# A change to a kernel

A Trainium2 kernel in raw Bass. Each change is traced through the code before it is run; then its result is given, and at the end why.

## The inputs

The reference program's inputs, by name, type and shape:

~~~text
x: float32 [16, 256, 2048]
ctx_4096: float32 [16, 256, 2048]
L0_xattn_Wq: float32 [512, 256]
L0_xattn_Wk: float32 [512, 256]
L0_xattn_Wv: float32 [512, 256]
L0_xattn_Wo: float32 [256, 512]
L0_xattn_bo: float32 [256]
L0_xattn_g: float32 [1, 256, 1]
L0_ffn_gate_w: float32 [8, 2048]
L0_ffn_lora_A: float32 [8, 64, 2048]
L0_ffn_lora_B: float32 [8, 2048, 64]
~~~

## The kernel

This version passes the check below. Parts that the changes do not touch are left out, as marked.

~~~python
from contextlib import ExitStack
import concourse.bass as bass
from concourse import mybir
F32, F16, BF16, U32 = mybir.dt.float32, mybir.dt.float16, mybir.dt.bfloat16, mybir.dt.uint32
ALU = mybir.AluOpType
ACT = mybir.ActivationFunctionType
X = mybir.AxisListType.X
P = 128
HI, LO = 0, 1
HEADS, DH, E_N = 8, 64, 8
S_Z = 2.0**8
S_W = 2.0**6
S_C = 2.0**4
S_K = 2.0**12
S_M = 2.0**8
S_Q = 2.0**10
S_H = 2.0**5
LN_EPS = 1e-5
NORM_FLOOR = 1e-12
RING = [5, 0, 4, 3]
Q_RING = [3, 0, 4]
PAIR = [1, 2]
GATE_BANK = RING[1]
KC_BANK = [4, 5]
M_BANK = 5
KT_LAG = 7
Q_LAG = 4
class Turn:
    def __init__(self, reg, off):
        self.reg, self.off = reg, off
    def at(self, per, k):
        const = self.off * per + k
        return const if self.reg is None else self.reg * per + const
    @property
    def index(self):
        return self.off if self.reg is None else self.reg + self.off
    @property
    def next(self):
        return Turn(self.reg, self.off + 1)
def build(nc, x, ctx, wqT, wkT, wvT, woT, bo, g, gateT, aT, bT, out):
    B, DIM, N = x.shape
    HID = HEADS * DH
    CC = DIM // P
    HC = HID // P
    NB = N // 512
    NT = N // P
    KTILES = HC * NB
    GROUPS = NT // 2
# ... lines 49 to 53 left out
    with es:
        def sb(name, shape, dt):
            return es.enter_context(nc.sbuf_tensor(name, shape, dt))
        def sem(name):
            return es.enter_context(nc.semaphore(name))
        wq = sb("wq", [P, 2, CC, HID], F16)
        wk = sb("wk", [P, 2, CC, HID], F16)
        wv = sb("wv", [P, 2, CC, HID], F16)
        wo = sb("wo", [P, 2, HC, DIM], F16)
        wa = sb("wa", [P, 2, NT, HID], F16)
        wb = sb("wb", [P, 2, HC, N], F16)
        wg = sb("wg", [P, NT, 2 * E_N], F16)
        wg_raw = sb("wg_raw", [P, NT, E_N], F32)
        ones = sb("ones", [P, P], F32)
        ident = sb("ident", [P, P], F32)
        ident16 = sb("ident16", [P, P], F16)
        minus1 = sb("minus1", [P, P], BF16)
        pairmask = sb("pairmask", [P, P], F32)
        experts = sb("experts", [P, E_N], F32)
        minus_half = sb("minus_half", [P, 512], F32)
        bo_c = sb("bo_c", [P, CC], F32)
        g_c = sb("g_c", [P, CC], F32)
        stage = sb("stage", [P, CC, N], F32)
        xres = sb("xres", [P, CC, N], F32)
        opnd = sb("opnd", [P, 2, CC, N], F16)
        ct_m = sb("ct_m", [P, 2 * NT * DIM], F16)
        yz = sb("yz", [P, CC, N], F32)
        zt = sb("zt", [P, 2 * 2 * 512], F16)
        kq = sb("kq", [P, 2, NT * HID], F16)
        ke = sb("ke", [P, 8, 512], F32)
        kmx = sb("kmx", [P, HC, NB], F32)
        nkm = sb("nkm", [P, HC], F32)
        ksum = sb("ksum", [P, HC], F32)
        krcp = sb("krcp", [P, HC], F32)
        qmx = sb("qmx", [P, 4, HEADS], BF16)
        qsum = sb("qsum", [P, 4, HEADS], F32)
        qrcp = sb("qrcp", [P, 4, HEADS], F32)
# ... lines 91 to 113 left out
        sq = ke[:, :, :].rearrange("p (b o) n -> p b o n", o=2)
# ... lines 115 to 122 left out
        hw = yz[:, 0, 0:CC * HID].rearrange("p (t d) -> p t d", t=CC)
        raw_w = wa[:, HI, :, :].rearrange("p n d -> p (n d)").bitcast(F32).rearrange("p (w n) -> p w n", w=4)
        raw_a = wb[:, :, :, :].rearrange("p h j n -> p (h j n)").bitcast(F32)
        raw_b = [yz[:, :, :].rearrange("p c n -> p (c n)"), xres[:, :, :].rearrange("p c n -> p (c n)")]
        ps = es.enter_context(nc.psum_tensor("ps", [P, 6, 512], F32))
        tp = es.enter_context(nc.psum_tensor("tp", [P, 2, 512], F32))
        w_in = [sem(f"w_in{i}") for i in range(4)]
        a_in, b_in, s_in = sem("a_in"), [sem("b_in0"), sem("b_in1")], sem("s_in")
        w_hi, w_lo = sem("w_hi"), sem("w_lo")
        consts, consts2, consts3 = sem("consts"), sem("consts2"), sem("consts3")
        ctx_in = [sem("ctx_in0"), sem("ctx_in1")]
        x_in = [sem("x_in0"), sem("x_in1")]
        res_in = [sem("res_in0"), sem("res_in1")]
# ... lines 136 to 140 left out
        ct_ready, ct_done = sem("ct_ready"), sem("ct_done")
        kt_ready, kt_hi, kt_done = sem("kt_ready"), sem("kt_hi"), sem("kt_done")
# ... lines 143 to 146 left out
        kr_done = sem("kr_done")
        m_ready, m_read, m_hi, m_split = sem("m_ready"), sem("m_read"), sem("m_hi"), sem("m_split")
        q_ready, q_max, q_sub, q_exp = sem("q_ready"), sem("q_max"), sem("q_sub"), sem("q_exp")
        q_sum, q_rcp, q_nrm = sem("q_sum"), sem("q_rcp"), sem("q_nrm")
        qt_ready, qt_hi, qt_done = sem("qt_ready"), sem("qt_hi"), sem("qt_done")
        out_ready, out_y, out_used = sem("out_ready"), sem("out_y"), sem("out_used")
        sqs_ready, ss_ready, ss_used = sem("sqs_ready"), sem("ss_ready"), sem("ss_used")
        r_ready, t_done = sem("r_ready"), sem("t_done")
        x2_done = sem("x2_done")
        st2_done, mv2_done, rs2_done = sem("st2_done"), sem("mv2_done"), sem("rs2_done")
        z2_ready = sem("z2_ready")
        zt_ready, zt_hi, zt_done, zt_used = sem("zt_ready"), sem("zt_hi"), sem("zt_done"), sem("zt_used")
        ha_ready, gate_step, gate_exp = sem("ha_ready"), sem("gate_step"), sem("gate_exp")
        gate_read, hw_done = sem("gate_read"), sem("hw_done")
        ht_ready, ht_hi, ht_done = sem("ht_ready"), sem("ht_hi"), sem("ht_done")
        y_ready, fin_done = sem("y_ready"), sem("fin_done")
        G_STEPS = 15
        block = es.enter_context(nc.Block())
        def turns(eng, body):
            body(Turn(None, 0), None, True)
            with eng.Fori(0, B - 2) as i:
                body(Turn(i, 1), Turn(i, 0), True)
            body(Turn(None, B - 1), Turn(None, B - 2), False)
            body(None, Turn(None, B - 1), False)
        WEIGHTS = [(raw_w[:, i, :], w_in[i], w) for i, w in enumerate((
# ... lines 172 to 181 left out
        W_PARTS, A_PART, B_PARTS = len(WEIGHTS), 5, 4
        @block.sync
        def _(sp):
            def load_ctx(a):
                for c in range(CC):
                    sp.dma_start(stage[:, c, :], c_v[a.index, :, c, :]).then_inc(ctx_in[c], 16)
            def load_x(a):
                for c in range(CC):
                    sp.wait_ge(ctx_split, a.at(2, c + 1))
                    sp.dma_start(stage[:, c, :], x_v[a.index, :, c, :]).then_inc(x_in[c], 16)
            load_ctx(Turn(None, 0))
            for i, w in enumerate((wkT, wqT, wvT, woT)):
                sp.dma_start(raw_w[:, i, :], w).then_inc(w_in[i], 16)
            for dst, src in ((wg_raw[:, :, :], gateT), (bo_c[:, :], bo), (g_c[:, :], g)):
                sp.dma_start(dst, src).then_inc(s_in, 16)
            load_x(Turn(None, 0))
            sp.dma_start(raw_a, aT).then_inc(a_in, 16)
            for i in range(2):
                sp.dma_start(raw_b[i], bT[:, i * 4096:(i + 1) * 4096]).then_inc(b_in[i], 16)
            def body(a, f, more):
                if more:
                    for c in range(CC):
                        sp.wait_ge(z1_split, a.at(2, c + 1))
                        sp.dma_start(stage[:, c, :], c_v[a.next.index, :, c, :]).then_inc(ctx_in[c], 16)
                for c in range(CC):
                    for h in range(2):
                        cols = slice(h * (N // 2), (h + 1) * (N // 2))
                        if f:
                            sp.wait_ge(fin_done, f.at(8, 4 * c + 2 * h + 2))
                            sp.dma_start(o_v[f.index, :, c, cols], xres[:, c, cols]).then_inc(out_done[c][h], 16)
                for c in range(CC):
                    for h in range(2):
                        cols = slice(h * (N // 2), (h + 1) * (N // 2))
                        if f:
                            sp.wait_ge(out_done[c][h], f.at(16, 16))
                        elif c + h == 0:
                            sp.wait_ge(w_lo, W_PARTS)
                        if a:
                            sp.dma_start(xres[:, c, cols], x_v[a.index, :, c, cols]).then_inc(res_in[h], 16)
                if more:
                    load_x(a.next)
            turns(sp, body)
        @block.gpsimd
        def _(pool):
            nc.gpsimd.memset(ident[:, :], 0.0).then_inc(consts, 1)
            nc.gpsimd.memset(ones[:, :], 1.0).then_inc(consts, 1)
            nc.gpsimd.memset(minus_half[:, :], -0.5).then_inc(consts, 1)
            for e in range(E_N):
                nc.gpsimd.memset(experts[:, e:e + 1], float(e)).then_inc(consts, 1)
            pool.wait_ge(consts, 11)
            nc.gpsimd.affine_select(out=ident[:, :], in_=ident[:, :], compare_op=ALU.not_equal, fill=1.0,
                                    base=0, pattern=[[-1, P]], channel_multiplier=1).then_inc(consts, 1)
            def body(a, f, more):
                if f:
                    inverse_norm(f, 3)
                    pool.wait_ge(res_in[1], f.at(32, 32))
                    add_x(f, 2)
                    add_x(f, 3)
                    rstd(f, ve2, rs2, mv2_done, rs2_done)
                if a:
                    rstd(a, ve1, rs1, mv1_done, rs1_done)
                    for i in range(NT):
                        pool.wait_ge(q_rcp, a.at(16, i + 1))
                        e = ke[:, i % 8, :].rearrange("p (h d) -> p h d", h=HEADS)
                        r = qrcp[:, i % 4, :].unsqueeze(2).to_broadcast([P, HEADS, DH])
                        nc.gpsimd.tensor_tensor(e, e, r, ALU.mult).then_inc(q_nrm, 1)
                    inverse_norm(a, 0)
                    inverse_norm(a, 1)
                    pool.wait_ge(res_in[0], a.at(32, 32))
                    add_x(a, 0)
                    inverse_norm(a, 2)
                    add_x(a, 1)
            def rstd(t, ve, rs, mv_done, rs_done):
                pool.wait_ge(mv_done, t.at(3, 3))
                nc.gpsimd.tensor_tensor(rs[:, :], ve[:, :], minus_half[:, 0:CC], ALU.pow).then_inc(rs_done, 1)
            def inverse_norm(t, nb):
                pool.wait_ge(ss_used, t.at(4, nb + 1))
                nc.gpsimd.tensor_tensor(sq[:, nb, 1, :], sq[:, nb, 1, :], minus_half[:, :], ALU.pow).then_inc(r_ready, 1)
            def add_x(t, nb):
                pool.wait_ge(t_done, t.at(8, 2 * nb + 2))
                cols = slice(nb * 512, nb * 512 + 512)
                nc.gpsimd.tensor_tensor(xres[:, :, cols], xres[:, :, cols], yz[:, :, cols],
                                        ALU.add).then_inc(x2_done, 1)
            turns(pool, body)
        @block.scalar
        def _(act):
            def split_ctx(a, c):
                act.wait_ge(ctx_in[c], a.at(16, 16))
                nc.scalar.activation(opnd[:, HI, c, :], stage[:, c, :], ACT.Copy, scale=S_C).then_inc(ctx_hi, 1)
            def split_weight(i):
                raw, landed, parts = WEIGHTS[i]
                act.wait_ge(landed, 48 if landed is s_in else 16)
                if i == A_PART:
                    act.wait_ge(w_lo, A_PART - 1)
                if i >= W_PARTS - B_PARTS:
                    act.wait_ge(w_lo, W_PARTS - B_PARTS)
                nc.scalar.activation(parts[:, HI, :], raw, ACT.Copy, scale=S_W).then_inc(w_hi, 1)
            for c in range(CC):
                split_ctx(Turn(None, 0), c)
            split_weight(0)
            def exp_k(a, j):
                act.wait_ge(k_max, a.at(4, j + 1))
                nc.scalar.activation(kraw[:, j % 2, :], kraw[:, j % 2, :], ACT.Exp, bias=nkm[:, j:j + 1],
                                     accum_out=ksum[:, j:j + 1]).then_inc(k_exp, 1)
            def kt_high(a, kg):
                act.wait_ge(kt_ready, a.at(16, kg + 1))
                j, t = kg // 4, kg % 4
                src = tp[:, kt_bank(kg), :].rearrange("p (n d) -> p n d", n=4)
                nc.scalar.activation(kt[:, HI, 4 * t:4 * t + 4, j * P:(j + 1) * P], src, ACT.Copy,
                                     scale=S_K).then_inc(kt_hi, 1)
            def out_tile(a, i):
                nb, o = i // CC, i % CC
                if i == 0 and a.reg is None and a.off == 0:
                    act.wait_ge(w_lo, W_PARTS)
                act.wait_ge(out_ready, a.at(8, i + 1))
                tile = ps[:, RING[i % 4], :]
                nc.scalar.activation(yz[:, o, nb * 512:nb * 512 + 512], tile, ACT.Identity,
                                     bias=bo_c[:, o:o + 1], scale=DH**-0.5 / (S_M * S_Q)).then_inc(out_y, 1)
                nc.scalar.activation(sq[:, nb, o, :], tile, ACT.Square,
                                     bias=bo_c[:, o:o + 1], scale=DH**-0.5 / (S_M * S_Q)).then_inc(out_used, 1)
            def body(a, f, more):
                for i in range(KTILES if a else 0):
                    if f and i % 4 == 0 and i < 8:
                        act.wait_ge(t_done, f.at(8, 4 + i))
                    act.wait_ge(k_ready, a.at(16, i + 1))
                    nc.scalar.activation(ke[:, i % 8, :], ps[:, RING[i % 4], :], ACT.Copy,
                                         scale=1.0 / (S_C * S_W)).then_inc(k_copied, 1)
                    if i % 4 == 1 and i > 4:
                        exp_k(a, i // 4 - 1)
                    if i % 2:
                        act.wait_ge(ct_ready, a.at(8, i // 2 + 1))
                        src = tp[:, 0, :].bitcast(F16).rearrange("p (h n c) -> p h n c", h=2, n=2)
                        nc.scalar.activation(ct[:, :, i - 1:i + 1, :], src, ACT.Copy).then_inc(ct_done, 1)
                    if i >= KT_LAG:
                        kt_high(a, i - KT_LAG)
                if a:
                    exp_k(a, 3)
                if not f:
                    for i in range(1, A_PART):
                        split_weight(i)
                for gr in range(GROUPS):
                    if f:
                        act.wait_ge(zt_ready, f.at(8, gr + 1))
                        if gr >= 2:
                            act.wait_ge(zt_used, f.at(GROUPS - 1, gr - 1))
                        nc.scalar.activation(z2t[:, gr % 2, HI, :, :], tp[:, 1, :].rearrange("p (n t) -> p n t", n=2),
                                             ACT.Copy, scale=S_Z).then_inc(zt_hi, 1)
                    if a and 9 + gr < KTILES:
                        kt_high(a, 9 + gr)
                if a:
                    act.wait_ge(ct_ready, a.at(8, 8))
                    for c in range(CC):
                        act.wait_ge(z1_f, a.at(2, c + 1))
                        nc.scalar.activation(opnd[:, HI, c, :], stage[:, c, :], ACT.Copy, scale=S_Z).then_inc(z1_hi, 1)
                if not f:
                    for i in range(A_PART, W_PARTS - B_PARTS):
                        split_weight(i)
                if f:
                    act.wait_ge(gate_step, f.at(G_STEPS, G_DIFF))
                    nc.scalar.activation(ge[:, :], gd[:, :], ACT.Exp).then_inc(gate_exp, 1)
                if a:
                    for c in range(CC):
                        act.wait_ge(kc_ready, a.at(2, c + 1))
                        nc.scalar.activation(kc[:, HI, c, :], ps[:, KC_BANK[c], :], ACT.Copy,
                                             scale=1.0 / (S_K * S_C)).then_inc(kc_hi, 1)
# ... lines 347 to 351 left out
                for s in range(1, NT + Q_LAG if a else 0):
                    if s <= NT:
                        act.wait_ge(q_sub, a.at(16, s))
                        nc.scalar.activation(ke[:, (s - 1) % 8, :], ps[:, Q_RING[(s - 1) % 3], :], ACT.Exp,
                                             scale=1.0 / (S_Z * S_W)).then_inc(q_exp, 1)
                    if s == BD_AT:
                        act.wait_ge(bd_f, a.at(1, 1))
                        nc.scalar.activation(bd[:, HI, :], bdf, ACT.Copy).then_inc(bd_hi, 1)
                    if s == M_AT:
                        act.wait_ge(m_read, a.at(4, 4))
                        nc.scalar.activation(mm[:, HI, :, :], mf, ACT.Copy).then_inc(m_hi, 1)
                    if not f and 1 <= s <= B_PARTS:
                        split_weight(W_PARTS - B_PARTS + s - 1)
                    if s >= Q_LAG:
                        i = s - Q_LAG
                        act.wait_ge(qt_ready, a.at(16, i + 1))
                        nc.scalar.activation(qn[:, HI, :, i * P:(i + 1) * P],
                                             tp[:, i % 2, :].rearrange("p (j n) -> p j n", j=HC),
                                             ACT.Copy, scale=S_Q).then_inc(qt_hi, 1)
                    if s > NT:
                        out_tile(a, s - NT - 1)
                for i in range(Q_LAG - 1, 8 if a else 0):
                    out_tile(a, i)
                    if more and i in SPLIT_AT:
                        act.wait_ge(q_ready, a.at(16, 16))
                        split_ctx(a.next, SPLIT_AT.index(i))
            G_DIFF = 7
            turns(act, body)
        @block.vector
        def _(dve):
            def low(out_, raw, scale, high):
                return nc.vector.scalar_tensor_tensor(out=out_, in0=raw, scalar=scale, in1=high,
                                                      op0=ALU.mult, op1=ALU.subtract)
            def split_ctx(a, c):
                dve.wait_ge(ctx_hi, a.at(2, c + 1))
                low(opnd[:, LO, c, :], stage[:, c, :], S_C, opnd[:, HI, c, :]).then_inc(ctx_split, 1)
            def split_weight(i):
                raw, _, parts = WEIGHTS[i]
                dve.wait_ge(w_hi, i + 1)
                low(parts[:, LO, :], raw, S_W, parts[:, HI, :]).then_inc(w_lo, 1)
# ... lines 392 to 398 left out
            dve.wait_ge(consts, 12)
            nc.vector.tensor_copy(ident16[:, :], ident[:, :]).then_inc(consts2, 1)
            nc.vector.tensor_scalar(minus1[:, :], ident[:, :], -1.0, None, ALU.mult).then_inc(consts2, 1)
            dve.wait_ge(consts2, 2)
            dve.wait_ge(consts3, 3)
            def carry():
                nc.vector.memset(carrier[:, :], 0.0)
            def max_k(a, i):
                dve.wait_ge(k_copied, a.at(16, i + 1))
                nc.vector.reduce_max(kmx[:, i // 4, i % 4:i % 4 + 1], ke[:, i % 8, :], X).then_inc(kmx_done, 1)
                if i % 4 == 3:
                    dve.wait_ge(kmx_done, a.at(16, i + 1))
                    nc.vector.tensor_reduce(nkm[:, i // 4:i // 4 + 1], kmx[:, i // 4, :], X, ALU.max,
                                            negate=True).then_inc(k_max, 1)
            def kt_low(a, kg):
                dve.wait_ge(kt_hi, a.at(16, kg + 1))
                j, t = kg // 4, kg % 4
                src = tp[:, kt_bank(kg), :].rearrange("p (n d) -> p n d", n=4)
                where = (slice(4 * t, 4 * t + 4), slice(j * P, (j + 1) * P))
                low(kt[:, LO, where[0], where[1]], src, S_K, kt[:, HI, where[0], where[1]]).then_inc(kt_done, 1)
            def sum_squares(t, nb):
                dve.wait_ge(out_used, t.at(8, 2 * nb + 2))
                nc.vector.tensor_tensor(sq[:, nb, 0, :], sq[:, nb, 0, :], sq[:, nb, 1, :], ALU.add).then_inc(sqs_ready, 1)
            def floor_norm(t, nb):
                dve.wait_ge(ss_ready, t.at(4, nb + 1))
                nc.vector.tensor_scalar(sq[:, nb, 1, :], ps[:, PAIR[nb % 2], :], NORM_FLOOR**2, None,
                                        ALU.max).then_inc(ss_used, 1)
            def scale_y(t, nb):
                dve.wait_ge(r_ready, t.at(4, nb + 1))
                for o in range(CC):
                    y = yz[:, o, nb * 512:nb * 512 + 512]
                    nc.vector.scalar_tensor_tensor(out=y, in0=y, scalar=g_c[:, o:o + 1], in1=sq[:, nb, 1, :],
                                                   op0=ALU.mult, op1=ALU.mult).then_inc(t_done, 1)
            def stats2(f, nb):
                dve.wait_ge(x2_done, f.at(4, nb + 1))
                for o in range(CC):
                    nc.vector.bn_stats(st2[:, o, nb, :], xres[:, o, nb * 512:nb * 512 + 512]).then_inc(st2_done, 1)
            def mean_rstd(t, st_done, st, mv, ve, rs, mv_done, rs_done):
                dve.wait_ge(st_done, t.at(8, 8))
                carry()
                for o in range(CC):
                    nc.vector.bn_aggr(mv[:, o, :], st[:, o, :, :].rearrange("p b s -> p (b s)")).then_inc(mv_done, 1)
                dve.wait_ge(mv_done, t.at(3, 2))
                nc.vector.tensor_scalar(ve[:, :], mv[:, :, 1], LN_EPS, None, ALU.add).then_inc(mv_done, 1)
                dve.wait_ge(rs_done, t.at(1, 1))
            def z2_rows(f, o):
                nc.vector.tensor_scalar(yz[:, o, :], xres[:, o, :], mv2[:, o, 0:1], rs2[:, o:o + 1],
                                        ALU.subtract, ALU.mult).then_inc(z2_ready, 1)
            def gate(f):
                n = [0]
                def step(ins, wait=True):
                    n[0] += 1
                    ins.then_inc(gate_step, 1)
                    if wait:
                        dve.wait_ge(gate_step, f.at(G_STEPS, n[0]))
# ... lines 454 to 480 left out
                        in0=ps[:, PAIR[t], :].rearrange("p (e r) -> p e r", e=E_N), scalar=S_H / (S_Z * S_W),
                        in1=gfull[:, t, :].unsqueeze(2).to_broadcast([P, E_N, DH]),
                        op0=ALU.mult, op1=ALU.mult).then_inc(hw_done, 1)
            def body(a, f, more):
                tail = {}
                if f:
                    tail = {0: [(scale_y, 2)], 1: [(floor_norm, 3), (stats2, 0)], 2: [(stats2, 1)], 3: [(scale_y, 3)],
                            4: [(stats2, 2)], 6: [(stats2, 3)]}
                for i in range(KTILES):
                    if a:
                        max_k(a, i)
                        if i >= KT_LAG:
                            kt_low(a, i - KT_LAG)
# ... lines 494 to 499 left out
                for gr in range(GROUPS):
                    if f:
                        dve.wait_ge(zt_hi, f.at(8, gr + 1))
                        low(z2t[:, gr % 2, LO, :, :], tp[:, 1, :].rearrange("p (n t) -> p n t", n=2), S_Z,
                            z2t[:, gr % 2, HI, :, :]).then_inc(zt_done, 1)
                    if a and 9 + gr < KTILES:
                        kt_low(a, 9 + gr)
# ... lines 507 to 541 left out
                for s in range(NT + Q_LAG + 1):
# ... lines 543 to 584 left out
                    if f and s >= Y_AT + 2 and (s - Y_AT) % 2 == 0 and s < Y_AT + 18:
                        u = (s - Y_AT) // 2 - 1
                        t, nb = u // NB, u % NB
                        dve.wait_ge(y_ready, f.at(8, u + 1))
                        acc = xres[:, t, nb * 512:nb * 512 + 512]
                        nc.vector.scalar_tensor_tensor(out=acc, in0=ps[:, PAIR[u % 2], :], scalar=1.0 / (S_H * S_W),
                                                       in1=acc, op0=ALU.mult, op1=ALU.add).then_inc(fin_done, 1)
                    if a and s == NT + Q_LAG - 1:
                        sum_squares(a, 0)
                for nb in range(1, NB if a else 1):
                    sum_squares(a, nb)
                    floor_norm(a, nb - 1)
                    if nb >= 2:
                        scale_y(a, nb - 2)
                    if more and nb >= 2:
                        split_ctx(a.next, nb - 2)
            turns(dve, body)
        @block.tensor
        def _(pe):
            def mac3(acc, l_hi, l_lo, r_hi, r_lo, first, last):
                nc.tensor.matmul(acc, l_hi, r_hi, start=first, stop=False)
                nc.tensor.matmul(acc, l_hi, r_lo, start=False, stop=False)
                return nc.tensor.matmul(acc, l_lo, r_hi, start=False, stop=last)
            pe.wait_ge(consts2, 2)
            def norms(t, nb):
                pe.wait_ge(sqs_ready, t.at(4, nb + 1))
                nc.tensor.matmul(ps[:, PAIR[nb % 2], :], ones[:, :], sq[:, nb, 0, :],
                                 start=True, stop=True).then_inc(ss_ready, 1)
            def out_tile(a, f, i):
                nb, o = i // CC, i % CC
                if o == 0:
                    pe.wait_ge(qt_done, a.at(16, 4 * nb + 4))
                if i == 0:
                    pe.wait_ge(m_split, a.at(1, 1))
                elif i < 4:
                    pe.wait_ge(q_exp, a.at(16, 13 + i))
                else:
                    pe.wait_ge(out_used, a.at(8, i - 3))
                for j in range(HC):
                    last = mac3(ps[:, RING[i % 4], :], mm[:, HI, j, o * P:(o + 1) * P], mm[:, LO, j, o * P:(o + 1) * P],
                                qn[:, HI, j, nb * 512:nb * 512 + 512], qn[:, LO, j, nb * 512:nb * 512 + 512],
                                j == 0, j == HC - 1)
                last.then_inc(out_ready, 1)
                if o == 1 and nb:
                    if nb == 3:
                        pe.wait_ge(ss_used, a.at(4, 1))
                    elif f:
                        pe.wait_ge(fin_done, f.at(8, 6 + nb))
                    norms(a, nb - 1)
            def kt_blocks(a, kg):
                j, t = kg // 4, kg % 4
                if t == 0:
                    pe.wait_ge(k_exp, a.at(4, j + 1))
                for q in range(4):
                    n = 4 * t + q
                    last = nc.tensor.transpose(tp[:, kt_bank(kg), q * P:(q + 1) * P],
                                               kraw[:, j % 2, n * P:(n + 1) * P], ident[:, :])
                last.then_inc(kt_ready, 1)
            def body(a, f, more):
                for i in range(KTILES if a else 0):
                    j, nb = i // NB, i % NB
                    if i == 0:
# ... lines 647 to 651 left out
                    elif f:
                        pe.wait_ge(out_used, f.at(8, 5 + i))
                    acc = ps[:, RING[i % 4], :]
                    for c in range(CC):
                        last = mac3(acc, wk[:, HI, c, j * P:(j + 1) * P], wk[:, LO, c, j * P:(j + 1) * P],
                                    opnd[:, HI, c, nb * 512:nb * 512 + 512], opnd[:, LO, c, nb * 512:nb * 512 + 512],
                                    c == 0, c == CC - 1)
                    last.then_inc(k_ready, 1)
                    if f and i == 0:
                        pe.wait_ge(ss_used, f.at(4, 2))
                        norms(f, 3)
                    if i % 2:
                        m = i // 2
                        if i - 1 >= KT_LAG:
                            pe.wait_ge(kt_done, a.at(16, i - KT_LAG))
                        elif m:
                            pe.wait_ge(ct_done, a.at(8, m))
                        dst = tp[:, 0, :].bitcast(F16).rearrange("p (h n c) -> p h n c", h=2, n=2)
                        for h in range(2):
                            for q in range(2):
                                for c in range(CC):
                                    n = 2 * m + q
                                    last = nc.tensor.transpose(dst[:, h, q, c * P:(c + 1) * P],
                                                               opnd[:, h, c, n * P:(n + 1) * P], ident16[:, :])
                        last.then_inc(ct_ready, 1)
                    if i >= KT_LAG:
                        kg = i - KT_LAG
                        if i % 2 == 0:
                            pe.wait_ge(ct_done, a.at(8, i // 2))
                        elif kg >= 2:
                            pe.wait_ge(kt_done, a.at(16, kg - 1))
                        kt_blocks(a, kg)
                if f and not a:
                    pe.wait_ge(ss_used, f.at(4, 2))
                    norms(f, 3)
                def z2_blocks(gr):
                    for q in range(2):
                        for t in range(CC):
                            n = 2 * gr + q
                            last = nc.tensor.transpose(tp[:, 1, (q * CC + t) * P:(q * CC + t + 1) * P],
                                                       yz[:, t, n * P:(n + 1) * P], ident[:, :])
                    last.then_inc(zt_ready, 1)
                if f:
                    if a:
                        pe.wait_ge(kt_done, a.at(16, 9))
                    pe.wait_ge(z2_ready, f.at(2, 2))
                    z2_blocks(0)
                for gr in range(GROUPS):
                    if a and 9 + gr < KTILES:
                        if gr == 0:
                            pe.wait_ge(ct_done, a.at(8, 8))
                        else:
                            pe.wait_ge(kt_done, a.at(16, 9 + gr))
                        kt_blocks(a, 9 + gr)
                    if not f:
                        continue
                    pe.wait_ge(zt_done, f.at(8, gr + 1))
                    if gr + 1 < GROUPS:
                        z2_blocks(gr + 1)
                    if gr == 0:
                        if a:
                            pe.wait_ge(k_copied, a.at(16, 14))
                        else:
                            pe.wait_ge(out_used, f.at(8, 6))
                    for q in range(2):
                        n = 2 * gr + q
                        for t in range(CC):
                            if gr == 0 and q == 0:
                                pe.wait_ge(ss_used, f.at(4, 3 + t))
                            z_hi = z2t[:, gr % 2, HI, q, t * P:(t + 1) * P]
                            z_lo = z2t[:, gr % 2, LO, q, t * P:(t + 1) * P]
                            ranks = ps[:, PAIR[t], :]
                            logits = ps[:, GATE_BANK, t * 2 * E_N:(t + 1) * 2 * E_N]
                            first, final = n == 0, n == NT - 1
                            nc.tensor.matmul(ranks, z_hi, wa[:, HI, n, :], start=first, stop=False)
# ... lines 727 to 730 left out
                            last = nc.tensor.matmul(logits, z_lo, wg[:, n, :], start=False, stop=final,
                                                    skip_group_check=True)
                    last.then_inc(ha_ready if gr == GROUPS - 1 else zt_used, 1)
                if a:
                    pe.wait_ge(k_copied, a.at(16, 16))
                    pe.wait_ge(ct_done, a.at(8, 8))
                    pe.wait_ge(kt_done, a.at(16, 16))
                    for n in range(NT):
                        for c in range(CC):
# ... lines 740 to 751 left out
                for s in range(NT + Q_LAG):
# ... lines 753 to 804 left out
                    if f and Y_AT <= s < Y_AT + 16:
                        u, half = (s - Y_AT) // 2, (s - Y_AT) % 2
                        t, nb = u // NB, u % NB
                        if half == 0:
                            if nb == 0:
                                pe.wait_ge(ht_done, f.at(2, t + 1))
                            if u >= 2:
                                pe.wait_ge(fin_done, f.at(8, u - 1))
                        for j in (2 * half, 2 * half + 1):
                            last = mac3(ps[:, PAIR[u % 2], :], hwt[:, HI, j, t * P:(t + 1) * P],
                                        hwt[:, LO, j, t * P:(t + 1) * P], wb[:, HI, j, nb * 512:nb * 512 + 512],
                                        wb[:, LO, j, nb * 512:nb * 512 + 512], j == 0, j == HC - 1)
                        if half:
                            last.then_inc(y_ready, 1)
                    if a and s >= NT:
                        out_tile(a, f, s - NT)
                if not f:
                    pe.wait_ge(w_lo, W_PARTS)
                for i in range(Q_LAG, 8 if a else 0):
                    out_tile(a, f, i)
            turns(pe, body)
CX_AT, BD_AT, MM_AT, M_AT, Y_AT = 2, 4, (5, 7), 9, 1
SPLIT_AT = (3, 5)
def kt_bank(kg):
    return (kg + KT_LAG) % 2 if kg < 9 else 0
def kernel(x, ctx_4096, L0_xattn_Wq, L0_xattn_Wk, L0_xattn_Wv, L0_xattn_Wo, L0_xattn_bo, L0_xattn_g,
           L0_ffn_gate_w, L0_ffn_lora_A, L0_ffn_lora_B):
    import numpy as np
    import concourse.bacc as bacc
    from concourse import mybir as mb
    from concourse.bass_utils import run_bass_kernel_spmd
    def chunks(w):
        k, m = w.shape
        return np.ascontiguousarray(w.reshape(k // P, P, m).transpose(1, 0, 2).reshape(P, -1))
    arr = {k: np.asarray(v) for k, v in dict(
        x=x, ctx=ctx_4096, wq=L0_xattn_Wq, wk=L0_xattn_Wk, wv=L0_xattn_Wv, wo=L0_xattn_Wo, bo=L0_xattn_bo,
        g=L0_xattn_g, gate=L0_ffn_gate_w, la=L0_ffn_lora_A, lb=L0_ffn_lora_B).items()}
    n = arr["x"].shape[2]
    ins = {
        "x": np.ascontiguousarray(arr["x"]),
        "ctx": np.ascontiguousarray(arr["ctx"]),
        "wqT": chunks(arr["wq"].T), "wkT": chunks(arr["wk"].T), "wvT": chunks(arr["wv"].T),
        "woT": chunks(arr["wo"].T),
        "bo": np.ascontiguousarray(arr["bo"].reshape(-1, P).T),
        "g": np.ascontiguousarray(arr["g"].reshape(-1, P).T),
        "gateT": chunks(arr["gate"].T).reshape(P, n // P, E_N),
        "aT": chunks(arr["la"].reshape(-1, n).T),
        "bT": chunks(arr["lb"].transpose(0, 2, 1).reshape(-1, n)),
    }
    nc = bacc.Bacc("TRN2", target_bir_lowering=False, num_devices=1, dynamic_dma_scratch_size=1024)
    args = [nc.dram_tensor(f"in_{k}", a.shape, mb.dt.from_np(a.dtype), kind="ExternalInput").ap() for k, a in ins.items()]
    out = nc.dram_tensor("out_0", arr["x"].shape, mb.dt.float32, kind="ExternalOutput").ap()
    build(nc, *args, out)
    r = run_bass_kernel_spmd(nc, [{f"in_{k}": a for k, a in ins.items()}], core_ids=[0])
    return r.results[0]["out_0"]
~~~

## The check

Each version is built for the chip and then run in the instruction-level simulator with its race detector on. The run must end, and the outputs must be finite and agree with the reference within bounds. A version can fail by a data race, a semaphore race, a deadlock, NaN or inf, wrong values, a read of memory that it has not written, or a refusal by the build. The simulator fills memory that was never written with NaN and refuses most reads of bytes that still belong to an earlier tile.

## Change 1, to the kernel above

~~~diff
--- before.py
+++ after.py
@@ -64,13 +64,13 @@
         wb = sb("wb", [P, 2, HC, N], F16)
         wg = sb("wg", [P, NT, 2 * E_N], F16)
         wg_raw = sb("wg_raw", [P, NT, E_N], F32)
-        ones = sb("ones", [P, P], F32)
+        ones = sb("ones", [P, 1], F32)
         ident = sb("ident", [P, P], F32)
         ident16 = sb("ident16", [P, P], F16)
         minus1 = sb("minus1", [P, P], BF16)
         pairmask = sb("pairmask", [P, P], F32)
         experts = sb("experts", [P, E_N], F32)
-        minus_half = sb("minus_half", [P, 512], F32)
+        minus_half = sb("minus_half", [P, 4], F32)
         bo_c = sb("bo_c", [P, CC], F32)
         g_c = sb("g_c", [P, CC], F32)
         stage = sb("stage", [P, CC, N], F32)
@@ -81,6 +81,8 @@
         zt = sb("zt", [P, 2 * 2 * 512], F16)
         kq = sb("kq", [P, 2, NT * HID], F16)
         ke = sb("ke", [P, 8, 512], F32)
+        ssq = sb("ssq", [P, NB, 4], F32)
+        rno = sb("rno", [P, NB, 4], F32)
         kmx = sb("kmx", [P, HC, NB], F32)
         nkm = sb("nkm", [P, HC], F32)
         ksum = sb("ksum", [P, HC], F32)
@@ -126,6 +128,8 @@
         raw_b = [yz[:, :, :].rearrange("p c n -> p (c n)"), xres[:, :, :].rearrange("p c n -> p (c n)")]
         ps = es.enter_context(nc.psum_tensor("ps", [P, 6, 512], F32))
         tp = es.enter_context(nc.psum_tensor("tp", [P, 2, 512], F32))
+        def kt_bank(kg):
+            return tp[:, 0, :] if kg >= 9 else tp[:, 1, :] if kg % 2 else ps[:, PAIR[0], :]
         w_in = [sem(f"w_in{i}") for i in range(4)]
         a_in, b_in, s_in = sem("a_in"), [sem("b_in0"), sem("b_in1")], sem("s_in")
         w_hi, w_lo = sem("w_hi"), sem("w_lo")
@@ -150,8 +154,8 @@
         q_sum, q_rcp, q_nrm = sem("q_sum"), sem("q_rcp"), sem("q_nrm")
         qt_ready, qt_hi, qt_done = sem("qt_ready"), sem("qt_hi"), sem("qt_done")
         out_ready, out_y, out_used = sem("out_ready"), sem("out_y"), sem("out_used")
-        sqs_ready, ss_ready, ss_used = sem("sqs_ready"), sem("ss_ready"), sem("ss_used")
-        r_ready, t_done = sem("r_ready"), sem("t_done")
+        ss_ready, ss_used, r_ready = sem("ss_ready"), sem("ss_used"), sem("r_ready")
+        rb_ready, t_done = sem("rb_ready"), sem("t_done")
         x2_done = sem("x2_done")
         st2_done, mv2_done, rs2_done = sem("st2_done"), sem("mv2_done"), sem("rs2_done")
         z2_ready = sem("z2_ready")
@@ -233,6 +237,7 @@
                                     base=0, pattern=[[-1, P]], channel_multiplier=1).then_inc(consts, 1)
             def body(a, f, more):
                 if f:
+                    add_x(f, 1)
                     inverse_norm(f, 3)
                     pool.wait_ge(res_in[1], f.at(32, 32))
                     add_x(f, 2)
@@ -250,13 +255,12 @@
                     pool.wait_ge(res_in[0], a.at(32, 32))
                     add_x(a, 0)
                     inverse_norm(a, 2)
-                    add_x(a, 1)
             def rstd(t, ve, rs, mv_done, rs_done):
                 pool.wait_ge(mv_done, t.at(3, 3))
                 nc.gpsimd.tensor_tensor(rs[:, :], ve[:, :], minus_half[:, 0:CC], ALU.pow).then_inc(rs_done, 1)
             def inverse_norm(t, nb):
                 pool.wait_ge(ss_used, t.at(4, nb + 1))
-                nc.gpsimd.tensor_tensor(sq[:, nb, 1, :], sq[:, nb, 1, :], minus_half[:, :], ALU.pow).then_inc(r_ready, 1)
+                nc.gpsimd.tensor_tensor(rno[:, nb, :], ssq[:, nb, :], minus_half[:, :], ALU.pow).then_inc(r_ready, 1)
             def add_x(t, nb):
                 pool.wait_ge(t_done, t.at(8, 2 * nb + 2))
                 cols = slice(nb * 512, nb * 512 + 512)
@@ -286,7 +290,7 @@
             def kt_high(a, kg):
                 act.wait_ge(kt_ready, a.at(16, kg + 1))
                 j, t = kg // 4, kg % 4
-                src = tp[:, kt_bank(kg), :].rearrange("p (n d) -> p n d", n=4)
+                src = kt_bank(kg).rearrange("p (n d) -> p n d", n=4)
                 nc.scalar.activation(kt[:, HI, 4 * t:4 * t + 4, j * P:(j + 1) * P], src, ACT.Copy,
                                      scale=S_K).then_inc(kt_hi, 1)
             def out_tile(a, i):
@@ -301,17 +305,15 @@
                                      bias=bo_c[:, o:o + 1], scale=DH**-0.5 / (S_M * S_Q)).then_inc(out_used, 1)
             def body(a, f, more):
                 for i in range(KTILES if a else 0):
-                    if f and i % 4 == 0 and i < 8:
-                        act.wait_ge(t_done, f.at(8, 4 + i))
                     act.wait_ge(k_ready, a.at(16, i + 1))
                     nc.scalar.activation(ke[:, i % 8, :], ps[:, RING[i % 4], :], ACT.Copy,
                                          scale=1.0 / (S_C * S_W)).then_inc(k_copied, 1)
-                    if i % 4 == 1 and i > 4:
-                        exp_k(a, i // 4 - 1)
                     if i % 2:
                         act.wait_ge(ct_ready, a.at(8, i // 2 + 1))
                         src = tp[:, 0, :].bitcast(F16).rearrange("p (h n c) -> p h n c", h=2, n=2)
                         nc.scalar.activation(ct[:, :, i - 1:i + 1, :], src, ACT.Copy).then_inc(ct_done, 1)
+                    if i % 4 == 1 and i > 4:
+                        exp_k(a, i // 4 - 1)
                     if i >= KT_LAG:
                         kt_high(a, i - KT_LAG)
                 if a:
@@ -370,11 +372,11 @@
                                              ACT.Copy, scale=S_Q).then_inc(qt_hi, 1)
                     if s > NT:
                         out_tile(a, s - NT - 1)
+                    if more and s in SPLIT_AT:
+                        act.wait_ge(q_ready, a.at(16, 16))
+                        split_ctx(a.next, SPLIT_AT.index(s))
                 for i in range(Q_LAG - 1, 8 if a else 0):
                     out_tile(a, i)
-                    if more and i in SPLIT_AT:
-                        act.wait_ge(q_ready, a.at(16, 16))
-                        split_ctx(a.next, SPLIT_AT.index(i))
             G_DIFF = 7
             turns(act, body)
         @block.vector
@@ -413,21 +415,18 @@
             def kt_low(a, kg):
                 dve.wait_ge(kt_hi, a.at(16, kg + 1))
                 j, t = kg // 4, kg % 4
-                src = tp[:, kt_bank(kg), :].rearrange("p (n d) -> p n d", n=4)
+                src = kt_bank(kg).rearrange("p (n d) -> p n d", n=4)
                 where = (slice(4 * t, 4 * t + 4), slice(j * P, (j + 1) * P))
                 low(kt[:, LO, where[0], where[1]], src, S_K, kt[:, HI, where[0], where[1]]).then_inc(kt_done, 1)
-            def sum_squares(t, nb):
-                dve.wait_ge(out_used, t.at(8, 2 * nb + 2))
-                nc.vector.tensor_tensor(sq[:, nb, 0, :], sq[:, nb, 0, :], sq[:, nb, 1, :], ALU.add).then_inc(sqs_ready, 1)
             def floor_norm(t, nb):
                 dve.wait_ge(ss_ready, t.at(4, nb + 1))
-                nc.vector.tensor_scalar(sq[:, nb, 1, :], ps[:, PAIR[nb % 2], :], NORM_FLOOR**2, None,
+                nc.vector.tensor_scalar(ssq[:, nb, :], ps[:, PAIR[nb % 2], 0:4], NORM_FLOOR**2, None,
                                         ALU.max).then_inc(ss_used, 1)
             def scale_y(t, nb):
-                dve.wait_ge(r_ready, t.at(4, nb + 1))
+                dve.wait_ge(rb_ready, t.at(4, nb + 1))
                 for o in range(CC):
                     y = yz[:, o, nb * 512:nb * 512 + 512]
-                    nc.vector.scalar_tensor_tensor(out=y, in0=y, scalar=g_c[:, o:o + 1], in1=sq[:, nb, 1, :],
+                    nc.vector.scalar_tensor_tensor(out=y, in0=y, scalar=g_c[:, o:o + 1], in1=ps[:, PAIR[nb % 2], :],
                                                    op0=ALU.mult, op1=ALU.mult).then_inc(t_done, 1)
             def stats2(f, nb):
                 dve.wait_ge(x2_done, f.at(4, nb + 1))
@@ -484,7 +483,7 @@
             def body(a, f, more):
                 tail = {}
                 if f:
-                    tail = {0: [(scale_y, 2)], 1: [(floor_norm, 3), (stats2, 0)], 2: [(stats2, 1)], 3: [(scale_y, 3)],
+                    tail = {0: [(floor_norm, 3), (stats2, 0)], 1: [(scale_y, 2)], 2: [(scale_y, 3), (stats2, 1)],
                             4: [(stats2, 2)], 6: [(stats2, 3)]}
                 for i in range(KTILES):
                     if a:
@@ -589,15 +588,11 @@
                         acc = xres[:, t, nb * 512:nb * 512 + 512]
                         nc.vector.scalar_tensor_tensor(out=acc, in0=ps[:, PAIR[u % 2], :], scalar=1.0 / (S_H * S_W),
                                                        in1=acc, op0=ALU.mult, op1=ALU.add).then_inc(fin_done, 1)
-                    if a and s == NT + Q_LAG - 1:
-                        sum_squares(a, 0)
-                for nb in range(1, NB if a else 1):
-                    sum_squares(a, nb)
-                    floor_norm(a, nb - 1)
-                    if nb >= 2:
-                        scale_y(a, nb - 2)
-                    if more and nb >= 2:
-                        split_ctx(a.next, nb - 2)
+                    if more and s - 1 in SPLIT_AT:
+                        split_ctx(a.next, SPLIT_AT.index(s - 1))
+                for nb in range(NB - 1 if a else 0):
+                    floor_norm(a, nb)
+                    scale_y(a, nb)
             turns(dve, body)
         @block.tensor
         def _(pe):
@@ -606,10 +601,23 @@
                 nc.tensor.matmul(acc, l_hi, r_lo, start=False, stop=False)
                 return nc.tensor.matmul(acc, l_lo, r_hi, start=False, stop=last)
             pe.wait_ge(consts2, 2)
-            def norms(t, nb):
-                pe.wait_ge(sqs_ready, t.at(4, nb + 1))
-                nc.tensor.matmul(ps[:, PAIR[nb % 2], :], ones[:, :], sq[:, nb, 0, :],
-                                 start=True, stop=True).then_inc(ss_ready, 1)
+            def squared_norms(t, f, nb):
+                pe.wait_ge(out_used, t.at(8, 2 * nb + 2))
+                if nb >= 2:
+                    pe.wait_ge(t_done, t.at(8, 2 * nb - 2))
+                elif f:
+                    pe.wait_ge(fin_done, f.at(8, 7 + nb))
+                for n in range(4):
+                    for o in range(CC):
+                        last = nc.tensor.matmul(ps[:, PAIR[nb % 2], n:n + 1], sq[:, nb, o, n * P:(n + 1) * P], ones[:, :],
+                                                start=o == 0, stop=o == CC - 1)
+                last.then_inc(ss_ready, 1)
+            def spread_norms(t, nb):
+                pe.wait_ge(r_ready, t.at(4, nb + 1))
+                for n in range(4):
+                    last = nc.tensor.transpose(ps[:, PAIR[nb % 2], n * P:(n + 1) * P],
+                                               rno[:, nb, n:n + 1].to_broadcast([P, P]), ident[:, :])
+                last.then_inc(rb_ready, 1)
             def out_tile(a, f, i):
                 nb, o = i // CC, i % CC
                 if o == 0:
@@ -625,19 +633,18 @@
                                 qn[:, HI, j, nb * 512:nb * 512 + 512], qn[:, LO, j, nb * 512:nb * 512 + 512],
                                 j == 0, j == HC - 1)
                 last.then_inc(out_ready, 1)
-                if o == 1 and nb:
-                    if nb == 3:
-                        pe.wait_ge(ss_used, a.at(4, 1))
-                    elif f:
-                        pe.wait_ge(fin_done, f.at(8, 6 + nb))
-                    norms(a, nb - 1)
+                if i >= 2:
+                    if o == 0:
+                        squared_norms(a, f, nb - 1)
+                    else:
+                        spread_norms(a, nb - 1)
             def kt_blocks(a, kg):
                 j, t = kg // 4, kg % 4
                 if t == 0:
                     pe.wait_ge(k_exp, a.at(4, j + 1))
                 for q in range(4):
                     n = 4 * t + q
-                    last = nc.tensor.transpose(tp[:, kt_bank(kg), q * P:(q + 1) * P],
+                    last = nc.tensor.transpose(kt_bank(kg)[:, q * P:(q + 1) * P],
                                                kraw[:, j % 2, n * P:(n + 1) * P], ident[:, :])
                 last.then_inc(kt_ready, 1)
             def body(a, f, more):
@@ -658,13 +665,12 @@
                                     c == 0, c == CC - 1)
                     last.then_inc(k_ready, 1)
                     if f and i == 0:
-                        pe.wait_ge(ss_used, f.at(4, 2))
-                        norms(f, 3)
+                        squared_norms(f, None, 3)
+                    if f and i == 2:
+                        spread_norms(f, 3)
                     if i % 2:
                         m = i // 2
-                        if i - 1 >= KT_LAG:
-                            pe.wait_ge(kt_done, a.at(16, i - KT_LAG))
-                        elif m:
+                        if m:
                             pe.wait_ge(ct_done, a.at(8, m))
                         dst = tp[:, 0, :].bitcast(F16).rearrange("p (h n c) -> p h n c", h=2, n=2)
                         for h in range(2):
@@ -676,14 +682,14 @@
                         last.then_inc(ct_ready, 1)
                     if i >= KT_LAG:
                         kg = i - KT_LAG
-                        if i % 2 == 0:
-                            pe.wait_ge(ct_done, a.at(8, i // 2))
-                        elif kg >= 2:
+                        if kg >= 2:
                             pe.wait_ge(kt_done, a.at(16, kg - 1))
+                        elif kg == 0 and f:
+                            pe.wait_ge(t_done, f.at(8, 6))
                         kt_blocks(a, kg)
                 if f and not a:
-                    pe.wait_ge(ss_used, f.at(4, 2))
-                    norms(f, 3)
+                    squared_norms(f, None, 3)
+                    spread_norms(f, 3)
                 def z2_blocks(gr):
                     for q in range(2):
                         for t in range(CC):
@@ -693,7 +699,7 @@
                     last.then_inc(zt_ready, 1)
                 if f:
                     if a:
-                        pe.wait_ge(kt_done, a.at(16, 9))
+                        pe.wait_ge(kt_done, a.at(16, 8))
                     pe.wait_ge(z2_ready, f.at(2, 2))
                     z2_blocks(0)
                 for gr in range(GROUPS):
@@ -717,7 +723,9 @@
                         n = 2 * gr + q
                         for t in range(CC):
                             if gr == 0 and q == 0:
-                                pe.wait_ge(ss_used, f.at(4, 3 + t))
+                                pe.wait_ge(t_done, f.at(8, 6 + 2 * t))
+                                if a and t == 0:
+                                    pe.wait_ge(kt_done, a.at(16, 9))
                             z_hi = z2t[:, gr % 2, HI, q, t * P:(t + 1) * P]
                             z_lo = z2t[:, gr % 2, LO, q, t * P:(t + 1) * P]
                             ranks = ps[:, PAIR[t], :]
@@ -824,9 +832,7 @@
                     out_tile(a, f, i)
             turns(pe, body)
 CX_AT, BD_AT, MM_AT, M_AT, Y_AT = 2, 4, (5, 7), 9, 1
-SPLIT_AT = (3, 5)
-def kt_bank(kg):
-    return (kg + KT_LAG) % 2 if kg < 9 else 0
+SPLIT_AT = (17, 18)
 def kernel(x, ctx_4096, L0_xattn_Wq, L0_xattn_Wk, L0_xattn_Wv, L0_xattn_Wo, L0_xattn_bo, L0_xattn_g,
            L0_ffn_gate_w, L0_ffn_lora_A, L0_ffn_lora_B):
     import numpy as np
~~~

### Trace

1. Hunks in order.
- `ones` becomes [P,1], `minus_half` [P,4]; `ssq` and `rno` [P,NB,4] are new.
- `kt_bank(kg)` now returns an AP: tp bank 0 for kg>=9, tp bank 1 for odd kg, ps bank 1 (`PAIR[0]`) for even kg.
- `sqs_ready` is dropped, `rb_ready` added.
- Pool: `add_x(f, 1)` moves to the next turn; `inverse_norm` works on `ssq` to `rno`.
- ACT: the `t_done` waits before the k copies go; `exp_k` moves after the ct copy; `split_ctx` moves to s = 17, 18.
- DVE: `sum_squares` goes; `floor_norm` reads columns 0:4; `scale_y` reads the PSUM bank; `tail` is reordered; the closing loop becomes `range(NB - 1)`.
- PE: `norms` becomes `squared_norms` and `spread_norms`; waits around ct, kt, z2 and ranks change.

2. Sizes. `t_done` and `out_used` count 8 per turn at CC=2 per nb, so NB=4, N=2048, NT=16, KTILES=16, GROUPS=8. SBUF per partition: `minus_half` falls by 2032 bytes, `ones` by 508, and the two new tiles take 128. The sum shrinks.

3. Are the new operands legal? `squared_norms` issues `nc.tensor.matmul(ps[:, PAIR[nb % 2], n:n + 1], sq[...n*P...], ones[:, :]`: stationary [128,128], moving [128,1], output one fp32 column. The four groups share a bank, and each start clears the bits of that bank. Every group ends before the next begins, and the Trainium skill says the clear touches bits, not data, so columns 0:4 survive. `spread_norms` transposes `rno[:, nb, n:n + 1].to_broadcast([P, P])` against `ident`, giving row c the value for token n*128+c on all partitions. In `scale_y`, `in0` is SBUF and `in1` PSUM: one PSUM tensor input, which is allowed. `pow` on Pool touches only SBUF, and `ssq` is written by `floor_norm` before `ss_used` lets Pool read it.

4. First turn, norm chain on PE. i=2: `squared_norms(a, f, 0)` waits `out_used` 2. i=3: `spread_norms(a, 0)` waits `r_ready` 1. Is there a cycle, since `floor_norm(0)` stands after DVE's s loop? PE's out tile 3 comes at s=19, after the other work of that iteration by program order; DVE's last split of q transposes then depends on earlier PE work and ACT's `qt_hi`. No edge back is printed (part of the s loop is left out). DVE then issues `floor_norm(a, 0)`, Pool raises `r_ready`, and PE goes on. nb=2 at i=6 waits `t_done` 2, met by `scale_y(a, 0)`. At i=7 `spread_norms(a, 2)` waits `r_ready` 3; Pool reaches `inverse_norm(a, 2)` after `add_x(a, 0)`, which needs `t_done` 2 and `res_in[0]`. The printed chain advances.

5. Does spreading overwrite the bank while `floor_norm` reads it? The spread waits `r_ready`, which follows `ss_used`, which follows the floor. Ordered.

6. Moved context split. ACT at s=17 and 18 waits `q_ready` 16, so the Q products have finished reading `opnd`. DVE splits at s=18 and 19, inside its range of 21. The stage load waited on `z1_split`. This closes.

7. Removed ACT waits. `ke[:, i % 8, :]` aliases `sq`: slot 0 is sq[0,0], slots 6 and 7 are sq[3]. The norm products are now the readers of `sq`. For slots 0 to 5 they precede the next turn's k products on PE; for sq[3], `squared_norms(f, None, 3)` stands after `k_ready` 1 and before `k_ready` 7 and 8. Matmuls complete in program order, so `k_ready` closes it.

8. How many times does DVE scale each nb? The closing loop is
`for nb in range(NB - 1 if a else 0): floor_norm(a, nb); scale_y(a, nb)`.
With NB=4 the trips are nb=0, 1, 2, so `scale_y` runs for 0, 1 and 2. The old loop scaled `nb - 2` for nb=2 and 3, that is 0 and 1 only. The new tail in the next turn is
`{0: [(floor_norm, 3), (stats2, 0)], 1: [(scale_y, 2)], 2: [(scale_y, 3), (stats2, 1)], ...}`.
It contains `(scale_y, 2)` again. Does anything skip it? The tail's executor is in left-out lines that the change does not touch, and the entry for key 1 is of the same form as the passing kernel's entries. So nb=2 is scaled in turn a and once more at i=1 of the next turn.

9. Can the second call run? It waits `rb_ready` f.at(4, 3); the spreads for 0, 1, 2 have already raised it to 3. ps bank 1 still holds the spread of nb=2, since kt block 0 overwrites it only at i=7. So the call executes and multiplies `yz[:, o, 1024:1536]` by g and the inverse norm again.

10. Counts. `t_done` after turn 0: scale 0 gives 2, scale 1 gives 4, scale 2 gives 6. Turn 1: the repeated scale 2 gives 7 and 8, scale 3 gives 9 and 10. The constants assume 8 per turn, so two extra increments accumulate each turn.

11. Pool in turn 1: `add_x(f, 1)` waits 4, `inverse_norm(f, 3)` waits `ss_used` 4 (DVE tail 0), then `res_in[1]`, then `add_x(f, 2)` waits `t_done` f.at(8, 6) = 6. That value is reached by the first scaling, in turn 0. Pool then reads `yz[:, :, 1024:1536]`. Meanwhile DVE at tail 1 rewrites the same columns. Does another edge order them? Pool's `ss_used` 4 comes from tail 0, before tail 1. DVE's `stats2(f, 0)` waits `x2_done` 1, which is `add_x` 0, and its next wait on `x2_done` is in tail 2. Neither side waits for the other, so the write and the read are unordered.

12. Next, `add_x(f, 3)` waits `t_done` 8, which the repeated scale of nb=2 supplies. The true scale of nb=3 brings 9 and 10, so Pool may read `yz[:, :, 1536:2048]` while `scale_y(f, 3)` writes it. A second unordered pair.

13. Similarly `ranks` waits `f.at(8, 8)` for bank 2, which no longer implies that `scale_y(f, 3)` has read it; `z2_ready` happens to follow that read on DVE, so that place is covered. kt block 0 waits 6, but `k_exp` needs `max_k` 3, issued after tail 1; completion of that earlier DVE read is implied only through DVE's pipeline.

14. Remaining kt changes. ct alone holds tp bank 0 until i=15; kg 1, 3, 5, 7 hold tp bank 1, even kg hold ps bank 1, and kg>=2 waits `kt_done` kg-1, the previous use of its bank. `z2_blocks(0)` waits `kt_done` 8 for tp bank 1, and ranks wait 9 for ps bank 1. Both close.

15. Weighing. The repeated `scale_y` for nb=2 is certain from the printed lines. It would also corrupt values, but the conflict between DVE's write and Pool's read of `yz` has no ordering on any schedule and arises from the second turn on, before outputs are compared. All `t_done` increments come from DVE, so no competing increment source appears. No printed wait lacks an increment. The forecast is a data race on `yz`, with wrong values as the second possibility.

Verdict before the run: it fails with a data race (chance of passing: 4 in 100).

### Result

The version failed with a data race.

~~~text
RaceCondition: Single-core race (core 0)
READ(yz) without proper synchronization with prior op WRITE(yz) which is DVE instruction #157, but this READ is only synchronized with DVE instructions through #156.
Prior Instruction I-1594 : DVE TensorScalarPtr wait:S[rb_ready]>=3 out=[dt.float32@yz_set+1024:[[4096, 128], [1, 512]]] in=[dt.float32@yz_set+1024:[[4096, 128], [1, 512]], dt.float32@g_c_set:[[2, 128], [1, 1]], dt.float32@ps_set+512:[[3072, 128], [1, 512]]] op0=AluOpType.mult reverse0=False op1=AluOpType.mult reverse1=False apply_transpose=False is_tensor_scalar_addr=False is_scalar_tensor_tensor=True is_tensor_tensor_scan=False negate_second_output=False  update:S[t_done]++1
Current Instruction I-1625 : DVE TensorScalarPtr wait:S[rb_ready]>=R[DVE_tmp_1622] out=[dt.float32@yz_set+1024:[[4096, 128], [1, 512]]] in=[dt.float32@yz_set+1024:[[4096, 128], [1, 512]], dt.float32@g_c_set:[[2, 128], [1, 1]], dt.float32@ps_set+512:[[3072, 128], [1, 512]]] op0=AluOpType.mult reverse0=False op1=AluOpType.mult reverse1=False apply_transpose=False is_tensor_scalar_addr=False is_scalar_tensor_tensor=True is_tensor_tensor_scan=False negate_second_output=False  update:S[t_done]++1
~~~

## Trying a fix

Steps 8 and 9 found it: I-1594 is the closing loop's `scale_y(a, 2)`, I-1625 the tail's repeat, whose read of `yz` is unsynchronized with DVE write #157. One call must go; delaying the loop's scaling by one block leaves tail entry 1 and the eight counts.

~~~diff
--- before.py
+++ after.py
@@ -593,5 +593,6 @@
                 for nb in range(NB - 1 if a else 0):
                     floor_norm(a, nb)
-                    scale_y(a, nb)
+                    if nb:
+                        scale_y(a, nb - 1)
             turns(dve, body)
         @block.tensor
~~~

The loop now floors 0, 1, 2 and scales 0, 1; the tail scales 2 and 3, so `t_done` rises by 8 per turn. `floor_norm(a, 1)` needs no `t_done`, and scale 0 still precedes floor 2, whose product waits for `t_done` 2. Bank 1 is reused only after `t_done` 6. Races hidden in the new kt banks or in left-out lines remain possible, but the printed waits close, so a pass is likely. Chance of passing: 83 in 100.

The patched version passed the check.

The run confirms that scaling nb 2 once, in the tail, passes the check; the patched version was not run on a chip. The patch cures the fault and keeps the rest of the change. It gives up only the earlier scaling: nb 0 and 1 now wait behind `floor_norm(a, 1)` and `floor_norm(a, 2)`, and nb 2 waits for the tail. Removing the tail's entry 1 instead is the other place to mend. "Bank 1 is reused only after `t_done` 6" is false: `squared_norms` for nb 2 reuses it after 2.

## Why change 1 failed

The deciding rule lies behind the message: a DVE read of an earlier DVE write needs a wait that covers that write, or an explicit drain. The second scaling's chain (`ss_used`, `r_ready`, `rb_ready`) reaches back to `floor_norm(a, 2)`, not past it to the first scaling. Before the change the closing loop scaled only 0 and 1, so the tail's nb 2 was the sole one.

A chip would be harmed (not run), by the duplicate more than by this pair: the Trainium skill measured one intervening Vector op removing a stale read, and at least `stats2` stands between. But `add_x(f, 2)` may read columns scaled twice, and two extra `t_done` increments release later waits early.

The trace in hindsight. The forecast was right. Step 8 decided it, and step 9 even noted that the second call's wait was already satisfied, but the trace then blamed Pool's read (steps 11 and 15), while the message names two DVE instructions on the same columns. The Pool pairs of steps 11 and 12 follow from the same duplicate; no run shows them, and the patched version lacks them, since each nb adds two increments once and each turn's scalings add 8 to `t_done`, the last four in the next turn's tail.

Step 3 is false in "giving row c the value for token n*128+c": the transpose puts it in column c, on every partition. Step 8 assumed the tail's unprinted executor, and I-1625 confirms it. Step 13's "covered" rests on DVE issue order and left-out lines, unsettled.

To carry over. When work moves between a turn's end and the next turn's tail, list every index each place handles, and check that an in-place operation runs once per index and that its semaphore count per turn still matches the constants in the waits.
